# GNN message kernel: part of the source-row gather moved from the GpSimd queue to SP row fetches, with the main loop unrolled by three turns

A Trainium2 kernel in raw Bass, reviewed for correctness before it was run.

## The reference

~~~python
import numpy as np
import jax
import jax.numpy as jnp
def _softmax(x, axis=-1):
    return jax.nn.softmax(x, axis=axis)
def _gelu(x):
    return jax.nn.gelu(x, approximate=True)
def _silu(x):
    return jax.nn.silu(x)
def _sigmoid(x):
    return jax.nn.sigmoid(x)
def _layernorm(x, axis=-1, eps=1e-05):
    m = jnp.mean(x, axis=axis, keepdims=True)
    v = jnp.var(x, axis=axis, keepdims=True)
    return (x - m) / jnp.sqrt(v + eps)
def _scatter_add(tgt, idx, src, axis=0):
    return tgt.at[idx].add(src)
def _segment_sum(src, seg, n):
    return jax.ops.segment_sum(src, seg, n)
kernel_name = 'mk_gnn_resnorm_d1_gnn_r8_602edb'
def setup_inputs(seed: int=0):
    np.random.seed(seed)
    _w = jnp.asarray
    def _rec_inputs():
        import jax
        import jax.numpy as jnp
        _gk = jax.random.key(seed)
        x = -0.0003713 + 1 * jax.random.normal(jax.random.fold_in(_gk, 1), (6250, 128), jnp.float32)
        _s = jax.random.randint(jax.random.fold_in(_gk, 2), (50000,), 0, 6250, jnp.int32)
        _d = jax.random.randint(jax.random.fold_in(_gk, 3), (50000,), 0, 6250, jnp.int32)
        _loop = jnp.arange(6250, dtype=jnp.int32)
        src = jnp.concatenate([_s, _d, _loop])
        dst = jnp.concatenate([_d, _s, _loop])
        _o = jnp.argsort(dst, stable=True)
        src = src[_o]
        dst = dst[_o]
        edge_attr_64 = 0.000102155 + 1.00015 * jax.random.normal(jax.random.fold_in(_gk, 11), (106250, 64), jnp.float32)
        edge_weight = jax.random.uniform(jax.random.fold_in(_gk, 13), (106250,), jnp.float32, 0.0, 0.999999)
        return (x, src, dst, edge_attr_64, edge_weight)
    x, src, dst, edge_attr_64, edge_weight = _rec_inputs()
    def _L0_gnn_setup():
        import jax, jax.numpy as jnp
        import numpy as np
        N_NODES = 12500
        N_EDGES = 62500
        IN_CH = 128
        EDGE_CH = 64
        def _glorot(key, shape):
            fan_in, fan_out = (shape[0], shape[1])
            lim = (6.0 / (fan_in + fan_out)) ** 0.5
            return jax.random.uniform(key, shape, jnp.float32, -lim, lim)
        key = jax.random.key(seed)
        ks = jax.random.split(key, 14)
        x = jax.random.normal(ks[0], (N_NODES, IN_CH), jnp.float32)
        edge_index = jax.random.randint(ks[1], (2, N_EDGES), 0, N_NODES, jnp.int64)
        edge_attr = jax.random.normal(ks[2], (N_EDGES, EDGE_CH), jnp.float32)
        timestamps = jax.random.uniform(ks[3], (N_EDGES,), jnp.float32)
        We1 = _glorot(ks[4], (EDGE_CH, 2 * EDGE_CH))
        be1 = jnp.zeros((2 * EDGE_CH,), jnp.float32)
        We2 = _glorot(ks[5], (2 * EDGE_CH, IN_CH))
        be2 = jnp.zeros((IN_CH,), jnp.float32)
        Wt = _glorot(ks[6], (1, IN_CH))
        bt = jnp.zeros((IN_CH,), jnp.float32)
        Wn1 = _glorot(ks[7], (2 * IN_CH, IN_CH))
        bn1 = jnp.zeros((IN_CH,), jnp.float32)
        Wn2 = _glorot(ks[8], (IN_CH, IN_CH))
        bn2 = jnp.zeros((IN_CH,), jnp.float32)
        return {'x': x, 'edge_index': edge_index, 'edge_attr': edge_attr, 'timestamps': timestamps, 'We1': We1, 'be1': be1, 'We2': We2, 'be2': be2, 'Wt': Wt, 'bt': bt, 'Wn1': Wn1, 'bn1': bn1, 'Wn2': Wn2, 'bn2': bn2}
    _L0_gnn_all = _L0_gnn_setup()
    _L0_gnn_in = {k: v for k, v in _L0_gnn_all.items() if k in ('We1', 'be1', 'We2', 'be2', 'Wt', 'bt', 'Wn1', 'bn1', 'Wn2', 'bn2')}
    del _L0_gnn_all
    return {'x': x, 'src': src, 'dst': dst, 'edge_attr_64': edge_attr_64, 'edge_weight': edge_weight, 'L0_gnn_We1': _L0_gnn_in['We1'], 'L0_gnn_be1': _L0_gnn_in['be1'], 'L0_gnn_We2': _L0_gnn_in['We2'], 'L0_gnn_be2': _L0_gnn_in['be2'], 'L0_gnn_Wt': _L0_gnn_in['Wt'], 'L0_gnn_bt': _L0_gnn_in['bt'], 'L0_gnn_Wn1': _L0_gnn_in['Wn1'], 'L0_gnn_bn1': _L0_gnn_in['bn1'], 'L0_gnn_Wn2': _L0_gnn_in['Wn2'], 'L0_gnn_bn2': _L0_gnn_in['bn2']}
def reference(x, src, dst, edge_attr_64, edge_weight, L0_gnn_We1, L0_gnn_be1, L0_gnn_We2, L0_gnn_be2, L0_gnn_Wt, L0_gnn_bt, L0_gnn_Wn1, L0_gnn_bn1, L0_gnn_Wn2, L0_gnn_bn2):
    import jax
    import jax.numpy as jnp
    def _L0_gnn_ref(x, edge_index, edge_attr, timestamps, We1, be1, We2, be2, Wt, bt, Wn1, bn1, Wn2, bn2):
        import jax, jax.numpy as jnp
        import numpy as np
        N_NODES = 12500
        N_EDGES = 62500
        IN_CH = 128
        EDGE_CH = 64
        def _glorot(key, shape):
            fan_in, fan_out = (shape[0], shape[1])
            lim = (6.0 / (fan_in + fan_out)) ** 0.5
            return jax.random.uniform(key, shape, jnp.float32, -lim, lim)
        ts = timestamps[:, None]
        ef = jax.nn.relu(edge_attr @ We1 + be1) @ We2 + be2
        tw = jax.nn.sigmoid(ts @ Wt + bt)
        ef = ef * tw
        row, col = (edge_index[0], edge_index[1])
        combined = jnp.concatenate([x[row], ef], axis=1)
        msg = jax.nn.relu(combined @ Wn1 + bn1) @ Wn2 + bn2
        out = jax.ops.segment_sum(msg, col, num_segments=x.shape[0])
        return out + x
    edge_index = jnp.stack([src, dst])
    x = _layernorm(x + _L0_gnn_ref(x, edge_index, edge_attr_64, edge_weight, L0_gnn_We1, L0_gnn_be1, L0_gnn_We2, L0_gnn_be2, L0_gnn_Wt, L0_gnn_bt, L0_gnn_Wn1, L0_gnn_bn1, L0_gnn_Wn2, L0_gnn_bn2), axis=-1)
    return x
_drawn_inputs = setup_inputs
def setup_inputs(seed=0):
    import zlib
    import numpy as np
    out = dict(_drawn_inputs(seed))
    spreads = {'L0_gnn_be1': (0.0, 0.1),
     'L0_gnn_be2': (0.0, 0.1),
     'L0_gnn_bt': (0.0, 0.678),
     'L0_gnn_bn1': (0.0, 0.1),
     'L0_gnn_bn2': (0.0, 0.1)}
    factors = {'edge_weight': 8.0, 'L0_gnn_Wt': 7.903}
    for name, (base, spread) in spreads.items():
        noise = np.random.default_rng([zlib.crc32(name.encode()), seed]).standard_normal(out[name].shape)
        drawn = base * np.exp(spread * noise) if base else spread * noise
        out[name] = jnp.asarray(drawn.astype(out[name].dtype))
    for name, factor in factors.items():
        out[name] = (out[name] * factor).astype(out[name].dtype)
    return out
~~~

## The kernel before

This version passed the check below.

Parts that the change does not touch are left out, as marked.

~~~python
from contextlib import ExitStack
import concourse.bass as bass
from concourse import mybir
ALU = mybir.AluOpType
ACT = mybir.ActivationFunctionType
AX_X = mybir.AxisListType.X
F32 = mybir.dt.float32
BF16 = mybir.dt.bfloat16
I32 = mybir.dt.int32
DVE_ENGINE = mybir.EngineType.DVE
PE_ENGINE = mybir.EngineType.PE
ACT_ENGINE = mybir.EngineType.Activation
P = 128
TILES = 4
GE = TILES * P
SG = 4
SE = SG * GE
W = 64
EPS = 1e-5
NEWTON = 3
NEWTON_START = 0x5f375a86
RSTD_STEPS = 3 + 3 * NEWTON
BT = 4
XCH = 2
RING = 4
PAIR = 2
PE2 = PAIR * GE
EF_LAG, MSG_LAG, H_LAG, SUM_LAG, ADD_LAG, SUPER_LAG = 1, 2, 3, 3, 4, 6
RAW, RAW_BEFORE = 8, 4
ORDER = [0, 2, 1, 3]
SRC_AT, DST_AT = 7, 15
def gnn_kernel(nc, x, src, dst, edge_attr, edge_weight, We1, be1, We2, be2, Wt, bt, Wn1, bn1, Wn2, bn2, out):
    N, C = x.shape
    E, F = edge_attr.shape
    SUPERS = 1 + E // SE
    G = SUPERS * SG
    SHARED = SUPERS * SE - E
    PAIRS = G // PAIR
    BODY = 4
    SLOTS = PAIR * BODY
    TURNS = SUPERS // 2
    SPAN_TABLES = 4
    SUFFIX_STEPS = next(n for n in range(16) if 1 << n >= SUPERS)
    STEPS = PAIRS + SUPER_LAG - 1
    ROWS = [P, G - P]
    BN = BT * P
    FULL = N // BN
    LAST = N - FULL * BN
    BLOCKS = [(P, BT)] * FULL + [(LAST, 1)]
    CHUNKS = FULL // XCH
    JOBS = BLOCKS + [(P, BT)] * RAW_BEFORE
    ZERO = -(-(N + W) // len(BLOCKS))
    assert C == P and F == 64 and E % SE and SUPERS % 2 == 0 and P < G <= 2 * P
    assert FULL % XCH == 0 and 0 < LAST <= P and 0 < SHARED <= GE
    assert TILES * C == BT * C and BT * C == BN and RAW == 2 * SG == SLOTS and RAW_BEFORE == SG
    table = nc.dram_tensor("node_table", (N, C), F32).ap()
    spans_dram = nc.dram_tensor("spans_dram", (G, 2), I32).ap()
    with ExitStack() as ctx:
        def sb(name, shape, dt=F32):
            return ctx.enter_context(nc.sbuf_tensor(name, shape, dt))
        def psum(name, shape):
            return ctx.enter_context(nc.psum_tensor(name, shape, F32))
        def sem(name):
            return ctx.enter_context(nc.semaphore(name))
# ... lines 65 to 69 left out
        wn2 = sb("wn2", [P, C])
        be1_c, be2_c, wt_c, bt_c = (sb(n, [P, 1]) for n in ("be1_c", "be2_c", "wt_c", "bt_c"))
        bn1_all = sb("bn1_all", [P, C])
        bn2_all = sb("bn2_all", [P, C])
        x_sb = sb("x_sb", [P, len(BLOCKS), BT * C])
        staged_own = sb("staged_own", [P, 3, BT * C])
        raw_own = sb("raw_own", [P, RAW - RAW_BEFORE, GE])
        acc = sb("acc", [P, 2, N + W])
        sums, counts = acc[:, 0, :], acc[:, 1, :]
        zero_c = sb("zero_c", [P, 1])
        src_rows = sb("src_rows", [P, 2, GE], I32)
        dst_rows = sb("dst_rows", [P, 2, GE], I32)
        span_f = sb("span_f", [P, 2, 2])
        span_i = sb("span_i", [P, 2, 2], I32)
        src_e = sb("src_e", [P, G, TILES], I32)
        raw_e = sb("raw_e", [P, RAW, TILES], I32)
        dst_e = sb("dst_e", [P, G, TILES])
        dst_more = sb("dst_more", [P, TILES])
        spans = sb("spans", [1, G, 2], I32)
        widths = sb("widths", [1, G])
        widest = sb("widest", [1, SUPERS], I32)
        widest_all = sb("widest_all", [1, 1], I32)
        least_from = sb("least_from", [1, 2, 2 * SUPERS])
        lowest = sb("lowest", [1, SUPERS], I32)
        ea = [sb(f"ea{i}", [P, SG, TILES * F]) for i in range(2)]
        ew = [sb(f"ew{i}", [P, SG, GE]) for i in range(2)]
        eaT = sb("eaT", [P, 2, PAIR * 2 * P])
        h1 = sb("h1", [P, 2, PE2])
        tw = sb("tw", [P, 2, PE2])
        efw = sb("efw", [P, 2, PE2])
        gathered = sb("gathered", [P, SLOTS, GE])
        h = sb("h", [P, SLOTS, GE])
        onehot = sb("onehot", [P, 2, PAIR * TILES, W])
        onehot_more = sb("onehot_more", [P, TILES, W])
        found = sb("found", [P, BODY, PAIR, 2, W])
        hits_more = sb("hits_more", [P, W])
        ids_f = h[:, 0:4, :].rearrange("p (a b) e -> p a b e", a=2)
        table_sb = ([h1[:, b // 2, b % 2 * GE:(b % 2 + 1) * GE] for b in range(RING)] + [tw[:, 0, 0:GE]]
                    + [gathered[:, b, :] for b in range(SLOTS)])
        raw_rows = ([h[:, SLOTS - RAW_BEFORE + g, :] for g in range(RAW_BEFORE)]
                    + [raw_own[:, g, :] for g in range(RAW - RAW_BEFORE)])
# ... lines 111 to 121 left out
        last_sums = [psS[:, 0:W], psT[:, 0:W]]
        xT_banks = [psT[:, :], psS[:, :]]
        table_banks = [psE[:, 0, :], psE[:, 1, :], psM[:, 0, :], psM[:, 1, :]]
        end_banks = [psM[:, 0, 0:C], psM[:, 1, 0:C], psE[:, 1, 0:C], psH[:, 0, 0:C]]
        ids_banks = [psH[:, 0, :], psH[:, 1, :]]
        raw_bank = psS[:, :]
        raw_xT = onehot[:, 1, :, :].rearrange("p t w -> p (t w)")
        wn1_in, weights_in, late_in, src_in, dst_in = (
            sem(n) for n in ("wn1_in", "weights_in", "late_in", "src_in", "dst_in"))
        x_in = [sem(f"x_in{i}") for i in range(CHUNKS + 1)]
        table_out = [sem(f"table_out{i}") for i in range(3)]
        span_out, spans_in = sem("span_out"), sem("spans_in")
        ea_in = [sem(f"ea_in{i}") for i in range(2)]
        ew_in = [sem(f"ew_in{i}") for i in range(2)]
        raw_e_in = [sem(f"raw_e_in{i}") for i in range(3)]
        raw_in = [sem(f"raw_in{i}") for i in range(RAW)]
        gather_in = [sem(f"gather_in{i}") for i in range(BODY)]
        last_gather_in = [sem(f"last_gather_in{i}") for i in range(1 + TILES)]
        y_out = sem("y_out")
        ident_ready, zero_ready, window_ids_ready, tables_zero = (
            sem(n) for n in ("ident_ready", "zero_ready", "window_ids_ready", "tables_zero"))
        xT_ps, xT_ready, table_ps, table_ready = (sem(n) for n in ("xT_ps", "xT_ready", "table_ps", "table_ready"))
        raw_xT_ps, raw_xT_ready, raw_ps, raw_ready = (
            sem(n) for n in ("raw_xT_ps", "raw_xT_ready", "raw_ps", "raw_ready"))
        src_cast, dst_cast, dst_moved = sem("src_cast"), sem("dst_cast"), sem("dst_moved")
        dst_shifted = sem("dst_shifted")
        src_ps, dst_ps, src_e_ready, dst_e_ready = (
            sem(n) for n in ("src_ps", "dst_ps", "src_e_ready", "dst_e_ready"))
        span_found, span_ready, spans_ready = (sem(n) for n in ("span_found", "span_ready", "spans_ready"))
        eaT_ps, eaT_ready, h1_ps, h1_ready, tw_ready = (
            sem(n) for n in ("eaT_ps", "eaT_ready", "h1_ps", "h1_ready", "tw_ready"))
        ef_ps, efw_ready, msg_ps, pre_ready, h_ready = (
            sem(n) for n in ("ef_ps", "efw_ready", "msg_ps", "pre_ready", "h_ready"))
        onehot_ready, hits_ready, last_counted = (sem(n) for n in ("onehot_ready", "hits_ready", "last_counted"))
        sum_ps, sums_ready, acc_added, y_copied = (
            sem(n) for n in ("sum_ps", "sums_ready", "acc_added", "y_copied"))
        last_pre, last_h = sem("last_pre"), sem("last_h")
        more_first, more_onehot, more_moved, more_hits, more_counted, more_sum, more_added = (
            sem(n) for n in ("more_first", "more_onehot", "more_moved", "more_hits", "more_counted", "more_sum",
                             "more_added"))
        staged, lowest_step, mean_var_ready = sem("staged"), sem("lowest_step"), sem("mean_var_ready")
        end_ps, end_y = sem("end_ps"), sem("end_y")
        mean_var = sb("mean_var", [P, BT + 1, 2])
        var, half, rstd, shift = (sb(n, [P, BT + 1]) for n in ("var", "half", "rstd", "shift"))
        bits = sb("bits", [P, BT + 1], I32)
        class Room:
            def __init__(self, name, rows, n, at, free, bank, sums, counts, y, x_at):
# ... lines 169 to 171 left out
                self.y_ps, self.y_ready, self.stats_ready, self.moments_ready = (
                    sem(f"{name}_{what}") for what in ("y_ps", "y_ready", "stats_ready", "moments_ready"))
                self.rstd_step, self.shift_ready, self.y_done = (
                    sem(f"{name}_{what}") for what in ("rstd_step", "shift_ready", "y_done"))
                self.free = free
        def tiled(a):
            return a.rearrange("p (t c) -> p t c", c=C)
        full = Room("full", P, BT, at=slice(0, BT), free=1, bank=psM[:, 0, :], sums=staged_sums, counts=staged_counts, y=y_rows,
                    x_at=lambda b, t, n: x_sb[:, bass.ds(b, 1), t * C:(t + n) * C]
                    .rearrange("p a (t c) -> p (a t) c", c=C))
        last = Room("last", LAST, 1, at=slice(BT, BT + 1), free=0, bank=psE[:, 0, :], sums=sums[:, FULL * BN:N], counts=counts[:, FULL * BN:N],
                    y=tiled(x_sb[0:LAST, FULL, 0:C]), x_at=lambda b, t, n: tiled(x_sb[0:LAST, FULL, t * C:(t + n) * C]))
        block = ctx.enter_context(nc.Block())
        def by_block(a):
            return a[0:FULL * BN].rearrange("(b p t) c -> p b (t c)", p=P, t=BT), a[FULL * BN:N]
        x_blocks, x_last = by_block(x)
        out_blocks, out_last = by_block(out)
        table_blocks, table_last = by_block(table)
        def wait(eng, semaphore, value):
            if not (isinstance(value, int) and value <= 0):
                eng.wait_ge(semaphore, value)
        def wait_table(eng):
            for r, n in enumerate((RING, RING, len(BLOCKS) - 2 * RING)):
                eng.wait_ge(table_out[r], 16 * n)
        def live(i, k, lag):
            return not isinstance(i, int) or 0 <= i * BODY + k - lag < PAIRS
        def upto(n):
            return min(n, PAIRS) if isinstance(n, int) else n
        def super_at(i, k):
            return i * 2 + (k - SUPER_LAG) // 2
        def super_live(i, k):
            return k % 2 == 0 and (not isinstance(i, int) or 0 <= super_at(i, k) < SUPERS)
        def super_place(k):
            return (k - SUPER_LAG) * PAIR % SLOTS
        checked = {}
        def straight_line(eng, step, finish):
            for s in range(STEPS):
                if s == BODY:
                    eng.wait_ge(spans_ready, SPAN_TABLES)
                    eng.nop(nofuse=True)
                step(s // BODY, s % BODY)
                finish(s // BODY, s % BODY)
        def main_loop(eng, engine, step, finish, end, held):
            checked[engine] = False
            for k in range(BODY):
                step(0, k)
            before = dict(held)
            eng.wait_ge(spans_ready, SPAN_TABLES)
            eng.nop(nofuse=True)
            most = nc.values_load(widest_all[0:1, 0:1], engines=(engine,), min_val=0, max_val=N - 1)
            with eng.If(most < W):
                for s in range(BODY, STEPS):
                    step(s // BODY, s % BODY)
                    finish(s // BODY, s % BODY)
                eng.nop(nofuse=True)
                end()
            with eng.Else():
                checked[engine] = True
                held.clear()
                held.update(before)
                for k in range(BODY):
                    step(1, k)
                    finish(1, k)
                held.clear()
                with eng.Fori(2, TURNS) as i:
                    for k in range(BODY):
                        step(i, k)
                        finish(i, k)
                held.clear()
                for s in range(PAIRS, STEPS):
                    step(s // BODY, s % BODY)
                    finish(s // BODY, s % BODY)
                eng.nop(nofuse=True)
                end()
        STAGE, TILE, Y, SCALE, ROWS_AT = 0, 1, 3, 0, 1
        def count_blocks(eng, name):
            blocks = eng.alloc_register(name)
            eng.reg_mov(blocks, 0)
            return blocks
        def lowest_of(engine, i):
            return nc.values_load(lowest[0:1, bass.ds(i * 2 - 2, 1)], engines=(engine,), min_val=0, max_val=N - 1)
        def finish_one(eng, blocks, low, work, last):
            b = eng.snap(blocks, min_val=0, max_val=FULL)
            with eng.If(low - b * BN >= BN):
                work(eng.snap(blocks, min_val=0, max_val=FULL - 1))
                if last:
                    eng.reg_add(blocks, blocks, 1)
        def widest_of(engine, m):
            return nc.values_load(widest[0:1, bass.ds(m, 1)], engines=(engine,), min_val=0, max_val=N - 1)
        def span_of(engine, g):
            return (nc.values_load(spans[0:1, bass.ds(g, 1), 0], engines=(engine,), min_val=0, max_val=N - 1),
                    nc.values_load(spans[0:1, bass.ds(g, 1), 1], engines=(engine,), min_val=0, max_val=N - 1))
        def least_of(engine, g):
            return nc.values_load_multi_w_load_instructions(
                spans[0:1, bass.ds(g, PAIR), 0], engines=(engine,), min_val=0, max_val=N - 1,
                skip_runtime_bounds_check_because="the least of the group's nodes, which the inputs bound")[1]
        def by_group(a):
            return [a[E - SE:E].rearrange("(g e) -> g e", e=GE),
                    a[0:(P - SG) * GE].rearrange("(g e) -> g e", e=GE),
                    a[(P - SG) * GE:(G - SG) * GE].rearrange("(g e) -> g e", e=GE)]
        col, row = "(c a) -> c a", "(a c) -> a c"
        loads_first = [(wn1[:, :, :], Wn1.rearrange("(a k) c -> k a c", k=P)),
                       (bn1_all[:, :], bn1.rearrange(row, a=1).to_broadcast([P, C]))]
        loads_act = [(we1[0:F, :], We1), (we1[F:2 * F, :], We1), (be1_c[:, :], be1.rearrange(col, a=1)),
                     (we2[:, :], We2)]
# ... lines 277 to 279 left out
        N_WEIGHTS = len(loads_act) + len(loads_sp)
        @block.sync
        def _(sp):
            def load_x(c):
                sp.dma_start(x_sb[:, c * XCH:(c + 1) * XCH, :],
                             x_blocks[:, c * XCH:(c + 1) * XCH, :]).then_inc(x_in[c], 16)
            def load_rows(tile, a, landed):
                last, first, second = by_group(a)
                for to, of in ((tile[0:SG, 0, :], last), (tile[SG:P, 0, :], first), (tile[0:ROWS[1], 1, :], second)):
                    sp.dma_start(to, of).then_inc(landed, 16)
            def load_edges(slot, start):
                sp.dma_start(ea[slot][:, :, :],
                             edge_attr[bass.ds(start, SE), :].rearrange("(g p j) f -> p g (j f)", p=P, j=TILES))\
                    .then_inc(ea_in[slot], 16)
            def load_weights_of(slot, start):
                sp.dma_start(ew[slot][:, :, :].rearrange("p g e -> p (g e)"),
                             edge_weight[bass.ds(start, SE)].rearrange("(a e) -> a e", a=1).to_broadcast([P, SE]))\
                    .then_inc(ew_in[slot], 16)
            def load_raw_e(n, a, b):
                part = src[E - SE:E] if a < SG else src[0:SE]
                sp.dma_start(raw_e[:, a:b, :], part.rearrange("(g p j) -> p g j", p=P, j=TILES)
                             [:, a % SG:(b - 1) % SG + 1, :]).then_inc(raw_e_in[n], 16)
            load_raw_e(0, 0, 2)
            for c in range(CHUNKS):
# ... lines 304 to 306 left out
                if c == 3:
                    load_raw_e(2, 4, 8)
                    load_rows(src_rows, src, src_in)
            sp.dma_start(x_sb[0:LAST, FULL, 0:C], x_last).then_inc(x_in[CHUNKS], 16)
            load_rows(dst_rows, dst, dst_in)
            for to, of in loads_sp:
                sp.dma_start(to, of).then_inc(weights_in, 16)
            for b, (rows, n) in enumerate(BLOCKS):
                sp.wait_ge(table_ready, b + 1)
                sp.dma_start(table_blocks[:, b, :] if b < FULL else table_last,
                             table_sb[b][0:rows, 0:n * C]).then_inc(table_out[min(b // RING, 2)], 16)
                if b == RING:
                    load_edges(0, E - SE)
            load_weights_of(0, E - SE)
            sp.wait_ge(span_ready, 2)
            for r in range(2):
                sp.dma_start(spans_dram[r * P:r * P + ROWS[r], :], span_i[0:ROWS[r], r, :]).then_inc(span_out, 16)
            load_edges(1, 0)
            sp.wait_ge(span_out, 32)
            sp.dma_start(spans[:, :, :], spans_dram.rearrange("(a g) k -> a g k", a=1)).then_inc(spans_in, 16)
            for to, of in loads_late:
                sp.dma_start(to, of).then_inc(late_in, 16)
            load_weights_of(1, 0)
            for m in range(2, SUPERS):
                sp.wait_ge(eaT_ps, (m - 1) * 2)
                load_edges(m % 2, (m - 1) * SE)
                sp.wait_ge(tw_ready, (m - 1) * 2)
                load_weights_of(m % 2, (m - 1) * SE)
            sp.wait_ge(last.y_done, 1)
            sp.dma_start(out_last, x_sb[0:LAST, FULL, 0:C]).then_inc(y_out, 16)
        @block.gpsimd
        def _(pool):
            pool.memset(ident[:, :], 0.0).then_inc(ident_ready, 1)
            pool.wait_ge(ident_ready, 1)
            pool.affine_select(out=ident[:, :], in_=ident[:, :], compare_op=ALU.not_equal, fill=1.0,
                               base=0, pattern=[[-1, P]], channel_multiplier=1).then_inc(ident_ready, 1)
            pool.iota(window_ids[:, :], pattern=[[1, W]], base=0, channel_multiplier=0,
                      allow_small_or_imprecise_dtypes=True).then_inc(window_ids_ready, 1)
            pool.memset(zero_c[:, :], 0.0).then_inc(zero_ready, 1)
            def gather_rows(to, rows, index, landed):
                pool.indirect_dma_start(to, None, rows, bass.IndirectOffsetOnAxis(index, 0)).then_inc(landed, 16)
            for g in range(RAW):
                if g % 2 == 0 and g <= SG:
                    pool.wait_ge(raw_e_in[g // 2], 16)
                for t in range(TILES):
                    gather_rows(raw_rows[g][:, t * C:(t + 1) * C], x, raw_e[:, g, ORDER[t]:ORDER[t] + 1], raw_in[g])
            pool.wait_ge(src_e_ready, 2)
            wait_table(pool)
            for p in range(RAW // PAIR, PAIRS):
                if p >= RAW // PAIR + BODY:
                    pool.wait_ge(pre_ready, p - (BODY - 1))
                    pool.nop(nofuse=True)
                for q in range(PAIR):
                    for t in range(TILES):
                        if p < PAIRS - 1:
                            landed = gather_in[p % BODY]
                        else:
                            landed = last_gather_in[0 if q == 0 else 1 + t]
                        gather_rows(gathered[:, p % BODY * PAIR + q, t * C:(t + 1) * C], table,
                                    src_e[:, p * PAIR + q, t:t + 1], landed)
        @block.scalar
        def _(act):
            for to, of in loads_first:
                act.dma_start(to, of).then_inc(wn1_in, 16)
            for to, of in loads_act:
                act.dma_start(to, of).then_inc(weights_in, 16)
            act.wait_ge(zero_ready, 1)
            nc.scalar.activation(shift[:, 0:1], zero_c[:, :], ACT.Sigmoid).then_inc(full.y_done, 1)
            def zero_counts(b):
                at = slice(b * ZERO, min(N + W, (b + 1) * ZERO))
                nc.scalar.activation(counts[:, at], zero_c[:, :].to_broadcast([P, at.stop - at.start]), ACT.Copy)\
                    .then_inc(tables_zero, 1)
            for b, (rows, n) in enumerate(JOBS):
                act.wait_ge(xT_ps, b + 1)
                wait(act, table_ps, b - (RING - 1))
                nc.scalar.activation(xT[:, b % RING, 0:n, 0:rows],
                                     xT_banks[b % 2].rearrange("p (t n) -> p t n", t=BT)[:, 0:n, 0:rows],
                                     ACT.Copy).then_inc(xT_ready, 1)
                if b < len(BLOCKS):
                    zero_counts(b)
            for b in range(2):
# ... lines 388 to 393 left out
            def copy_sums(g, k):
                if g < PAIRS - 1:
                    act.wait_ge(sum_ps, g + 1)
                    nc.scalar.activation(found[:, k % BODY, :, 0, :], pair_sums, ACT.Copy).then_inc(sums_ready, 1)
                    return
                for q in range(PAIR):
                    act.wait_ge(sum_ps, g + 1 + q)
                    nc.scalar.activation(found[:, k % BODY, q, 0, :], last_sums[q], ACT.Copy).then_inc(sums_ready, 1)
            def relu(at):
                return nc.scalar.activation(at, at, ACT.Relu)
            def relu_last(at):
                act.wait_ge(last_pre, 1)
# ... lines 406 to 409 left out
            def copy_raw(n):
                act.wait_ge(raw_xT_ps, n + 1)
                nc.scalar.activation(raw_xT, raw_bank, ACT.Copy).then_inc(raw_xT_ready, 1)
            def step(i, k):
                s = i * BODY + k
                if live(i, k, ADD_LAG):
# ... lines 416 to 420 left out
                if live(i, k, H_LAG):
                    g = s - H_LAG
                    at = g % BODY * PAIR
                    if g < PAIRS - 1:
                        act.wait_ge(pre_ready, g + 1)
                        relu(h[:, at:at + PAIR, :].rearrange("p q e -> p (q e)")).then_inc(h_ready, 1)
                    else:
# ... lines 428 to 467 left out
            def store_block(b):
                act.wait_ge(full.y_done, b * BT + (BT + full.free))
                act.dma_start(out_blocks[:, bass.ds(b, 1), :], x_sb[:, bass.ds(b, 1), :]).then_inc(y_out, 16)
            def finish(i, k):
                if k == ROWS_AT and 2 <= i <= TURNS:
                    finish_one(act, blocks, low["now"], make_block, True)
# ... lines 474 to 476 left out
            with act.If(b < FULL):
# ... lines 478 to 480 left out
                with act.If(b < FULL - 1):
                    with act.Fori(b + 1, FULL) as b:
                        make_block(b)
            act.wait_ge(y_out, 16 * (FULL + 1))
        @block.tensor
        def _(pe):
# ... lines 487 to 492 left out
            def transpose_x(b):
                rows, n = JOBS[b]
                if b >= len(BLOCKS):
                    pe.wait_ge(raw_in[b - len(BLOCKS)], 16 * TILES)
                elif b % XCH == 0:
                    pe.wait_ge(x_in[b // XCH], 16)
# ... lines 499 to 568 left out
            def add_up(to, k, q, t):
                return nc.tensor.matmul(to, h[:, (k - SUM_LAG) % BODY * PAIR + q, t * C:(t + 1) * C],
                                        onehot[:, (k - SUM_LAG) % 2, q * TILES + t, :],
                                        start=(t == 0), stop=(t == TILES - 1))
            def step(i, k):
                s = i * BODY + k
                if checked[PE_ENGINE] and super_live(i, k):
# ... lines 576 to 617 left out
                if live(i, k, EF_LAG):
                    if raw and k == EF_LAG:
                        pe.wait_ge(table_ready, len(JOBS))
                        pe.wait_ge(h1_ready, 1)
                    if isinstance(i, int) and s - EF_LAG == PAIRS - 1:
# ... lines 623 to 645 left out
            def sum_last(k):
                pe.wait_ge(sums_ready, PAIRS - 1)
                for q in range(PAIR):
                    for t in range(TILES):
                        pe.wait_ge(last_h, 1 if q == 0 else 2 + t)
                        mm = add_up(last_sums[q], k, q, t)
                    mm.then_inc(sum_ps, 1)
# ... lines 653 to 659 left out
            def raw_product(n):
# ... lines 661 to 664 left out
                mm.then_inc(raw_ps, 1)
            def finish(i, k):
                pass
            def finish_all(b):
# ... lines 669 to 677 left out
            def end():
# ... lines 679 to 681 left out
                with pe.If(b < FULL):
# ... lines 683 to 691 left out
                    for q in range(BT):
                        nc.tensor.matmul(end_banks[q], full.sums[:, q * P:(q + 1) * P], wn2[:, :],
                                         start=False, stop=True).then_inc(end_ps if q < BT - 1 else full.y_ps, 1)
                    with pe.If(b < FULL - 1):
                        with pe.Fori(b + 1, FULL) as b:
# ... lines 697 to 702 left out
        def _(dve):
# ... lines 704 to 726 left out
            def find_lowest():
# ... lines 728 to 744 left out
                dve.wait_ge(lowest_step, SUFFIX_STEPS + 2)
                nc.vector.tensor_copy(lowest[:, :], least_from[:, SUFFIX_STEPS % 2, 0:SUPERS]).then_inc(spans_ready, 1)
            def ids_part(b):
                if b == 5:
# ... lines 749 to 776 left out
            dve.wait_ge(weights_in, 16 * N_WEIGHTS)
            dve.wait_ge(tables_zero, 1 + len(BLOCKS))
            windows = dve.alloc_register("dve_windows")
            dve.reg_mov(windows, 0)
# ... lines 781 to 791 left out
            def add_at(to, lo, what):
                at = to[:, bass.ds(lo, W)]
                return nc.vector.tensor_tensor(at, at, what, ALU.add)
            def add_found(lo, place, q):
                at = acc[:, :, bass.ds(lo, W)]
                return nc.vector.tensor_tensor(at, at, found[:, place, q, :, :], ALU.add)
            def more_windows(m, s, wide):
                with dve.If(wide >= W):
                    dve.wait_ge(acc_added, upto(s - ADD_LAG) * PAIR)
                    for q in range(SG):
                        lo, hi = span_of(DVE_ENGINE, m * SG + q)
                        with dve.If(hi - lo >= W):
                            dve.reg_add(wide_groups, wide_groups, 1)
                            nc.vector.tensor_scalar(dst_more[:, :], dst_of(m * SG + q), -float(W), None, ALU.add)\
                                .then_inc(more_first, 1)
                            dve.wait_ge(more_first, dve.snap(wide_groups, min_val=1))
                            dve.nop(nofuse=True)
                            with dve.Fori(lo + W, hi + 1, W) as at:
# ... lines 810 to 823 left out
            ahead = {}
            def add_last(lo, place):
                g = G - 1
                dve.wait_ge(acc_added, g)
                add_at(counts, lo, found[:, place, 1, 1, :]).then_inc(last_counted, 1)
                if not checked[DVE_ENGINE]:
                    stage_first_counts()
                dve.wait_ge(sums_ready, PAIRS + 1)
                add_at(sums, lo, found[:, place, 1, 0, :]).then_inc(acc_added, 1)
            def make_pre(to, of, rows):
                return nc.vector.tensor_tensor(to, of, rows, ALU.add)
            def hot(g, k, q):
                find_hits(onehot[:, (k - MSG_LAG) % 2, q * TILES:(q + 1) * TILES, :],
                          dst_e[:, bass.ds(g * PAIR + q, 1), :].rearrange("p a t -> p (a t)")).then_inc(onehot_ready, 1)
            def step(i, k):
                s = i * BODY + k
# ... lines 840 to 851 left out
                if live(i, k, MSG_LAG):
                    g = s - MSG_LAG
                    if isinstance(g, int) and g == 0:
                        dve.wait_ge(dst_e_ready, 2)
                    hot(g, k, 0)
                if live(i, k, ADD_LAG):
                    g = s - ADD_LAG
                    if isinstance(g, int) and g == PAIRS - 1:
                        add_last(lows[1], (k - ADD_LAG) % BODY)
                    else:
                        dve.wait_ge(acc_added, g * PAIR + 1)
                        add_found(lows[1], (k - ADD_LAG) % BODY, 1).then_inc(acc_added, 1)
                if live(i, k, MSG_LAG):
                    g = s - MSG_LAG
                    hot(g, k, 1)
                    dve.wait_ge(onehot_ready, (g + 1) * PAIR)
                    nc.vector.tensor_reduce(
                        found[:, (k - MSG_LAG) % BODY, :, 1, :],
                        onehot[:, (k - MSG_LAG) % 2, :, :].rearrange("p (q t) w -> p q w t", q=PAIR), AX_X, ALU.add)\
                        .then_inc(hits_ready, 1)
                if isinstance(i, int) and s == 0:
                    add_raw_bias(0)
                if live(i, k, MSG_LAG):
                    g = s - MSG_LAG
                    place = (k - MSG_LAG) % BODY
                    at = slice(place * PAIR, (place + 1) * PAIR)
                    dve.wait_ge(msg_ps, g + 1)
                    if isinstance(g, int) and g == PAIRS - 1:
                        pre_last(place * PAIR)
                    else:
                        if isinstance(g, int) and g < RAW // PAIR:
                            rows = raw_pairs[g]
                            if g < RAW_BEFORE // PAIR:
                                dve.wait_ge(table_ready, len(BLOCKS) + (g + 1) * PAIR)
                            else:
                                dve.wait_ge(raw_ready, (g + 1) * PAIR - RAW_BEFORE)
                        else:
                            rows = gathered[:, at, :]
                            dve.wait_ge(gather_in[place], (i - 1 if k < MSG_LAG else i) * (16 * TILES * PAIR))
                        make_pre(h[:, at, :], psM[:, :, :], rows).then_inc(pre_ready, 1)
                if isinstance(i, int) and s == 2:
                    add_raw_bias(2)
                if live(i, k, EF_LAG):
                    g = s - EF_LAG
                    dve.wait_ge(ef_ps, g + 1)
                    if isinstance(i, int) and s < ADD_LAG:
                        dve.wait_ge(tw_ready, g + 1)
                    nc.vector.scalar_tensor_tensor(efw[:, (k - EF_LAG) % 2, :],
                                                   psE[:, :, :].rearrange("p r e -> p (r e)"), be2_c[:, :],
                                                   tw[:, (k - EF_LAG) % 2, :], ALU.add, ALU.mult)\
                        .then_inc(efw_ready, 1)
                if isinstance(i, int) and s == 1:
                    add_raw_bias(1)
                    find_lowest()
                if k < BODY - 1 and live(i, k + 1, ADD_LAG):
                    ahead[k + 1] = least_of(DVE_ENGINE, (s + 1 - ADD_LAG) * PAIR)
            def add_raw_bias(n):
                dve.wait_ge(raw_ps, n + 1)
                add_bias(raw_rows[RAW_BEFORE + n], raw_bank).then_inc(raw_ready, 1)
            def pre_last(at):
                dve.wait_ge(last_gather_in[0], 16 * TILES)
                make_pre(h[:, at, :], psM[:, 0, :], gathered[:, at, :]).then_inc(last_pre, 1)
                for t in range(TILES):
                    of = slice(t * C, (t + 1) * C)
                    dve.wait_ge(last_gather_in[1 + t], 16)
                    make_pre(h[:, at + 1, of], psM[:, 1, of], gathered[:, at + 1, of]).then_inc(last_pre, 1)
            blocks = count_blocks(dve, "dve_blocks")
            def stage_one(b, to, of):
                nc.vector.tensor_copy(to.rearrange("c (t p) -> c t p", t=BT),
                                      of[:, bass.ds(b * BN, BN)].rearrange("c (p t) -> c t p", t=BT))\
                    .then_inc(staged, 1)
            def stage(b):
                stage_one(b, staged_counts, counts)
                stage_one(b, staged_sums, sums)
            def stage_first_counts():
                b = dve.snap(blocks, min_val=0, max_val=FULL)
                with dve.If(b < FULL):
                    dve.wait_ge(last_counted, 1)
                    dve.nop(nofuse=True)
                    stage_one(dve.snap(blocks, min_val=0, max_val=FULL - 1), staged_counts, counts)
            def make_y(room, b, n, product):
                nc.vector.scalar_tensor_tensor(room.y, room.x_at(b, 0, n), 2.0, product,
# ... lines 934 to 983 left out
            low = {}
            def finish(i, k):
                if k == SCALE and not (isinstance(i, int) and not 2 <= i <= TURNS):
                    finish_one(dve, blocks, lowest_of(DVE_ENGINE, i - 1), block_scale, True)
# ... lines 988 to 1049 left out
_INS = ['x', 'src', 'dst', 'edge_attr_64', 'edge_weight', 'L0_gnn_We1', 'L0_gnn_be1', 'L0_gnn_We2', 'L0_gnn_be2',
        'L0_gnn_Wt', 'L0_gnn_bt', 'L0_gnn_Wn1', 'L0_gnn_bn1', 'L0_gnn_Wn2', 'L0_gnn_bn2']
_OUT = ((6250, 128), 'float32')
def kernel(**inputs):
# ... lines 1054 to 1059 left out
    for name in _INS:
        a = _np.ascontiguousarray(inputs[name])
        arrays[f"in_{name}"] = a
        args.append(nc.dram_tensor(f"in_{name}", a.shape, _mybir.dt.from_np(a.dtype), kind="ExternalInput").ap())
    shape, dtype = _OUT
    args.append(nc.dram_tensor("out_y", shape, _mybir.dt.from_np(_np.dtype(dtype)), kind="ExternalOutput").ap())
# ... lines 1066 to 1069 left out
~~~

## The change

The GpSimd queue issues every indirect gather of the node table, so the change takes one 128-row tile out of every third turn away from it. SP reads those source ids from `src_rows` into registers, fetches the rows one by one into a two-slot buffer `fetched`, and copies the tile into `gathered` once its slot is free. The dynamic loop now covers `PERIOD` turns per trip, so that the turn with the lighter gather always sits at a known place. VectorE waits on `gather_few` and `rows_in` for those pairs, and on recounted `gather_in[0]` values for the others.

~~~diff
--- before.py
+++ after.py
@@ -8,8 +8,9 @@
 BF16 = mybir.dt.bfloat16
 I32 = mybir.dt.int32
 DVE_ENGINE = mybir.EngineType.DVE
 PE_ENGINE = mybir.EngineType.PE
+SP_ENGINE = mybir.EngineType.SP
 ACT_ENGINE = mybir.EngineType.Activation
 P = 128
 TILES = 4
 GE = TILES * P
@@ -26,8 +27,9 @@
 PAIR = 2
 PE2 = PAIR * GE
 EF_LAG, MSG_LAG, H_LAG, SUM_LAG, ADD_LAG, SUPER_LAG = 1, 2, 3, 3, 4, 6
 RAW, RAW_BEFORE = 8, 4
+FETCH_SUPERS = 6
 ORDER = [0, 2, 1, 3]
 SRC_AT, DST_AT = 7, 15
 def gnn_kernel(nc, x, src, dst, edge_attr, edge_weight, We1, be1, We2, be2, Wt, bt, Wn1, bn1, Wn2, bn2, out):
     N, C = x.shape
@@ -41,8 +43,11 @@
     TURNS = SUPERS // 2
     SPAN_TABLES = 4
     SUFFIX_STEPS = next(n for n in range(16) if 1 << n >= SUPERS)
     STEPS = PAIRS + SUPER_LAG - 1
+    PERIOD, FIRST = FETCH_SUPERS // 2, 2
+    assert (TURNS - FIRST) % PERIOD == 0
+    FETCHED = [2 * (m + FETCH_SUPERS) for m in range(2, SUPERS - FETCH_SUPERS + 1, FETCH_SUPERS)]
     ROWS = [P, G - P]
     BN = BT * P
     FULL = N // BN
     LAST = N - FULL * BN
@@ -84,8 +89,9 @@
         src_e = sb("src_e", [P, G, TILES], I32)
         raw_e = sb("raw_e", [P, RAW, TILES], I32)
         dst_e = sb("dst_e", [P, G, TILES])
         dst_more = sb("dst_more", [P, TILES])
+        fetched = sb("fetched", [P, 2, C])
         spans = sb("spans", [1, G, 2], I32)
         widths = sb("widths", [1, G])
         widest = sb("widest", [1, SUPERS], I32)
         widest_all = sb("widest_all", [1, 1], I32)
@@ -136,9 +142,10 @@
         raw_e_in = [sem(f"raw_e_in{i}") for i in range(3)]
         raw_in = [sem(f"raw_in{i}") for i in range(RAW)]
         gather_in = [sem(f"gather_in{i}") for i in range(BODY)]
         last_gather_in = [sem(f"last_gather_in{i}") for i in range(1 + TILES)]
-        y_out = sem("y_out")
+        y_out, rows_in, gather_few = (sem(n) for n in ("y_out", "rows_in", "gather_few"))
+        fetched_in = [sem(f"fetched_in{i}") for i in range(2)]
         ident_ready, zero_ready, window_ids_ready, tables_zero = (
             sem(n) for n in ("ident_ready", "zero_ready", "window_ids_ready", "tables_zero"))
         xT_ps, xT_ready, table_ps, table_ready = (sem(n) for n in ("xT_ps", "xT_ready", "table_ps", "table_ready"))
         raw_xT_ps, raw_xT_ready, raw_ps, raw_ready = (
@@ -202,9 +209,9 @@
         def super_live(i, k):
             return k % 2 == 0 and (not isinstance(i, int) or 0 <= super_at(i, k) < SUPERS)
         def super_place(k):
             return (k - SUPER_LAG) * PAIR % SLOTS
-        checked = {}
+        checked, period = {}, {}
         def straight_line(eng, step, finish):
             for s in range(STEPS):
                 if s == BODY:
                     eng.wait_ge(spans_ready, SPAN_TABLES)
@@ -232,12 +239,14 @@
                 for k in range(BODY):
                     step(1, k)
                     finish(1, k)
                 held.clear()
-                with eng.Fori(2, TURNS) as i:
-                    for k in range(BODY):
-                        step(i, k)
-                        finish(i, k)
+                with eng.Fori(0, (TURNS - FIRST) // PERIOD) as n:
+                    for c in range(PERIOD):
+                        period[engine] = n, c
+                        for k in range(BODY):
+                            step(n * PERIOD + (FIRST + c), k)
+                            finish(n * PERIOD + (FIRST + c), k)
                 held.clear()
                 for s in range(PAIRS, STEPS):
                     step(s // BODY, s % BODY)
                     finish(s // BODY, s % BODY)
@@ -326,13 +335,40 @@
             sp.dma_start(spans[:, :, :], spans_dram.rearrange("(a g) k -> a g k", a=1)).then_inc(spans_in, 16)
             for to, of in loads_late:
                 sp.dma_start(to, of).then_inc(late_in, 16)
             load_weights_of(1, 0)
+            def fetch_rows(n, part, parts):
+                g = FETCHED[n] * PAIR + PAIR - 1
+                rows = src_rows[g % P:g % P + 1, g // P, :].rearrange("a (p j) -> a p j", j=TILES)
+                at = [q * P // parts for q in (part, part + 1)]
+                if part == 0 and n > 1:
+                    sp.wait_ge(pre_ready, FETCHED[n - 2] + 1)
+                _, picked = nc.values_load_multi_w_load_instructions(
+                    rows[:, at[0]:at[1], ORDER[TILES - 1]], engines=(SP_ENGINE,), min_val=0, max_val=N - 1,
+                    skip_runtime_bounds_check_because="the sources of the group's edges, which the inputs bound")
+                for p, row in enumerate(picked, at[0]):
+                    sp.dma_start(fetched[p:p + 1, n % 2, :], table[bass.ds(row, 1), :]).then_inc(fetched_in[n % 2], 16)
+            def hand_over(n):
+                p = FETCHED[n]
+                sp.wait_ge(fetched_in[n % 2], 16 * P * (n // 2 + 1))
+                sp.wait_ge(pre_ready, p - (BODY - 1))
+                sp.dma_start(gathered[:, p % BODY * PAIR + PAIR - 1, (TILES - 1) * C:TILES * C], fetched[:, n % 2, :])\
+                    .then_inc(rows_in, 16)
+            wait_table(sp)
             for m in range(2, SUPERS):
+                n, part = (m - 2) // FETCH_SUPERS, (m - 2) % FETCH_SUPERS
                 sp.wait_ge(eaT_ps, (m - 1) * 2)
                 load_edges(m % 2, (m - 1) * SE)
+                if part == 1 and n > 0:
+                    hand_over(n - 1)
+                if n < len(FETCHED):
+                    fetch_rows(n, 2 * part, 2 * FETCH_SUPERS)
                 sp.wait_ge(tw_ready, (m - 1) * 2)
                 load_weights_of(m % 2, (m - 1) * SE)
+                if n < len(FETCHED):
+                    fetch_rows(n, 2 * part + 1, 2 * FETCH_SUPERS)
+            if (SUPERS - 2) // FETCH_SUPERS * FETCH_SUPERS == SUPERS - 2:
+                hand_over(len(FETCHED) - 1)
             sp.wait_ge(last.y_done, 1)
             sp.dma_start(out_last, x_sb[0:LAST, FULL, 0:C]).then_inc(y_out, 16)
         @block.gpsimd
         def _(pool):
@@ -358,13 +394,14 @@
                     pool.nop(nofuse=True)
                 for q in range(PAIR):
                     for t in range(TILES):
                         if p < PAIRS - 1:
-                            landed = gather_in[p % BODY]
+                            landed = gather_few if p in FETCHED else gather_in[p % BODY]
                         else:
                             landed = last_gather_in[0 if q == 0 else 1 + t]
-                        gather_rows(gathered[:, p % BODY * PAIR + q, t * C:(t + 1) * C], table,
-                                    src_e[:, p * PAIR + q, t:t + 1], landed)
+                        if not (p in FETCHED and (q, t) == (PAIR - 1, TILES - 1)):
+                            gather_rows(gathered[:, p % BODY * PAIR + q, t * C:(t + 1) * C], table,
+                                        src_e[:, p * PAIR + q, t:t + 1], landed)
         @block.scalar
         def _(act):
             for to, of in loads_first:
                 act.dma_start(to, of).then_inc(wn1_in, 16)
@@ -886,9 +923,9 @@
                             else:
                                 dve.wait_ge(raw_ready, (g + 1) * PAIR - RAW_BEFORE)
                         else:
                             rows = gathered[:, at, :]
-                            dve.wait_ge(gather_in[place], (i - 1 if k < MSG_LAG else i) * (16 * TILES * PAIR))
+                            wait_rows(i, k, place)
                         make_pre(h[:, at, :], psM[:, :, :], rows).then_inc(pre_ready, 1)
                 if isinstance(i, int) and s == 2:
                     add_raw_bias(2)
                 if live(i, k, EF_LAG):
@@ -904,8 +941,19 @@
                     add_raw_bias(1)
                     find_lowest()
                 if k < BODY - 1 and live(i, k + 1, ADD_LAG):
                     ahead[k + 1] = least_of(DVE_ENGINE, (s + 1 - ADD_LAG) * PAIR)
+            def wait_rows(i, k, place):
+                whole = 16 * TILES * PAIR
+                if place != FETCHED[0] % BODY:
+                    dve.wait_ge(gather_in[place], (i - 1 if k < MSG_LAG else i) * whole)
+                    return
+                n, c = divmod(i - FIRST, PERIOD) if isinstance(i, int) else period[DVE_ENGINE]
+                if c < PERIOD - 1:
+                    dve.wait_ge(gather_in[place], n * ((PERIOD - 1) * whole) + (FIRST + c) * whole)
+                else:
+                    dve.wait_ge(gather_few, n * (whole - 16) + (whole - 16))
+                    dve.wait_ge(rows_in, n * 16 + 16)
             def add_raw_bias(n):
                 dve.wait_ge(raw_ps, n + 1)
                 add_bias(raw_rows[RAW_BEFORE + n], raw_bank).then_inc(raw_ready, 1)
             def pre_last(at):
~~~

## The check

The check is the build for the chip, then a run in the instruction-level simulator with its race detector on. The run must end, and the outputs must be finite and agree with the reference within bounds. The ways it can end:

A. it passes
B. a data race: two accesses to the same memory (SBUF, PSUM or DRAM) that nothing orders, a PSUM bank conflict among them
C. a semaphore race: a wait that different increments can meet, or an increment or clear that is not ordered with a wait and can change what the wait sees
D. deadlock or hang: instructions wait on each other for ever, whether the build finds the cycle, the simulator stops, or the run times out
E. NaN or inf turns up in an output or on the way
F. wrong values: finite, but they differ from the reference by more than the check allows
G. a read of memory that was never written or still holds another tile's data, or an access out of bounds
H. the build refuses the kernel: no space, an operand or instruction that the hardware rules do not allow, or a check of the builder such as low-precision accumulation
I. the chip stops the program with an error

## The review, before the run

**Sizes.** E = 106250 gives SUPERS = 52, G = 208, PAIRS = 104 and TURNS = 26. PERIOD = 3 and FIRST = 2, so the loop makes 8 trips. `FETCHED` is 16, 28, 40, 52, 64, 76, 88, 100, all of place 0.

**SP schedule: safe.** Fetch n runs over m = 2+6n to 7+6n, and all twelve parts run for n = 0..7. `hand_over(n)` runs at m = 6n+9. The last is at m = 51, where `part == 1`. The trailing `if` is false because 48 ≠ 50, so nothing is handed over twice.

**`fetched` and `fetched_in`: safe.** Each fetch adds 16·128. `hand_over(n)` waits `16 * P * (n // 2 + 1)` before fetch n+2 is issued, so the count is exact. Slot reuse waits `pre_ready >= FETCHED[n - 2] + 1`. That follows VectorE's `rows_in` wait, so the copy out has landed.

**Copy into `gathered`: safe.** It waits `pre_ready >= p - (BODY - 1)`, the same guard as the gathers. Pair p+4's gathers wait for `pre_ready >= p + 1`.

**Deadlock: none found.** At m, `hand_over` handles p = 2(m-1) and needs `pre_ready` p-3. VectorE needs no later SP load to reach that value.

**Row indices: consistent.** Group g sits at `src_rows[g % P, g // P]`. Column `ORDER[3]` is 3, and the partition is p, as in the raw path. `wait_table(sp)` orders the table reads. The `src_in` ordering appears to reach SP through `table_ready`, by way of omitted lines.

**Space: tight.** The SBUF tensors come to about 206 KiB per partition. The extra 1 KiB seems to fit the roughly 208 KiB that the Trainium skill's SBUF page leaves usable. Semaphores are below the 256 on the core, of which some are reserved.

**VectorE waits inside the loop: right.** Turns 2 and 3 wait `gather_in[0]` for 256 and 384. Turn 4 waits `gather_few` 112 and `rows_in` 16. Turn 5 waits 512, for pairs 4, 8, 12 and 20. Turn 25 gives n = 7, c = 2, which is pair 100.

**Turn 1: the place of least trust.** `step(1, k)` runs before the loop, and turn 1 also runs in the straight branch. At k = 2, g = 4. `g < RAW // PAIR` is 4 < 4, which is false, so `rows = gathered[:, at, :]` and `wait_rows(1, 2, 0)` is called.

Place 0 equals `FETCHED[0] % BODY`, so the early return is skipped. Then `divmod(i - FIRST, PERIOD)` is `divmod(-1, 3)` = (-1, 2). c = 2 equals `PERIOD - 1`, so the fetched branch is taken. Its waits are `gather_few >= -112 + 112 = 0` and `rows_in >= -16 + 16 = 0`. Both are met at once.

Pair 4 is not in `FETCHED`. GpSimd gathers all eight of its tiles on `gather_in[0]`, and the old code waited 128 there. Now `make_pre` reads `gathered[:, 0:2, :]` while nothing orders it after those DMA writes.

No other wait closes the gap. `msg_ps` comes from TensorE, whose visible waits do not cover the table gathers. `raw_in` covers earlier gathers only. GpSimd issues pairs 4 to 7 without waiting on `pre_ready`. The DMA page of the Trainium skill makes the full completion count the only proof that the data has landed.

There is a second consequence. Pair 8's gathers are released by `pre_ready >= 5`, which no longer implies that pair 4's gathers finished. Two sets of DMA writes to the same slots are therefore unordered too.

The slots are not unwritten, because `table_sb` staged blocks 5 and 6 in `gathered[:, 0:2]`. A late gather gives finite stale rows rather than NaN. A race detector should report the access before the output comparison.

**Zero waits.** `wait_ge` with 0 is legal but useless, so a refusal by the builder is unlikely.

Chances: A 4%, B 86%, C 2%, D 1%, E 0.5%, F 2%, G 0.5%, H 3.5%, I 0.5%.

Forecast: B

## The result

The version failed with a data race.

~~~text
RaceCondition: Single-core race (core 0)
READ(gathered) without proper synchronization with prior op WRITE(gathered) that updates gather_in0 to 16, but this READ only waited on gather_in0 >= 0. The prior op is SDMA packets on SWDGE queue 0 (qPoolDynamic) engines 0,1,2,3,4,5,6,7,8,9,10,11,12,13,14,15 (#32 on engine 0).
Prior Instruction I-7721 :  PL DMACopy out=[dt.float32@gathered_set:[[4096, 128], [1, 128]]] in=[dt.float32@node_table_set:[[128, 6250], [1, 128]], dt.int32@src_e_set+32:[[832, 128], [1, 1]], R[Pool_last_index_7719]] queue=qPoolDynamic mode=Copy oob_is_err=True cce_op=AluOpType.bypass single_packet=False ant_dge_precooked=False  update:S[gather_in0]+=16
Current Instruction I-21856 : DVE TensorTensor wait:S[rows_in]>=0 out=[dt.float32@h_set:[[4096, 128], [1, 1024]]] in=[dt.float32@psM_set:[[1024, 128], [1, 1024]], dt.float32@gathered_set:[[4096, 128], [1, 1024]]] op=AluOpType.add  update:S[pre_ready]++1
~~~

## The repair

A later version passed the same check. Against the failing version:

~~~diff
--- before.py
+++ after.py
@@ -941,19 +941,19 @@
                     add_raw_bias(1)
                     find_lowest()
                 if k < BODY - 1 and live(i, k + 1, ADD_LAG):
                     ahead[k + 1] = least_of(DVE_ENGINE, (s + 1 - ADD_LAG) * PAIR)
             def wait_rows(i, k, place):
                 whole = 16 * TILES * PAIR
                 if place != FETCHED[0] % BODY:
                     dve.wait_ge(gather_in[place], (i - 1 if k < MSG_LAG else i) * whole)
                     return
-                n, c = divmod(i - FIRST, PERIOD) if isinstance(i, int) else period[DVE_ENGINE]
+                n, c = period[DVE_ENGINE] if not isinstance(i, int) else divmod(i - FIRST, PERIOD) if i >= FIRST else (0, -1)
                 if c < PERIOD - 1:
                     dve.wait_ge(gather_in[place], n * ((PERIOD - 1) * whole) + (FIRST + c) * whole)
                 else:
                     dve.wait_ge(gather_few, n * (whole - 16) + (whole - 16))
                     dve.wait_ge(rows_in, n * 16 + 16)
             def add_raw_bias(n):
                 dve.wait_ge(raw_ps, n + 1)
                 add_bias(raw_rows[RAW_BEFORE + n], raw_bank).then_inc(raw_ready, 1)
             def pre_last(at):
~~~

## Why

**The fault.** `wait_rows` serves every place-0 pair that reads `gathered`, but its turn arithmetic is valid only from turn `FIRST` = 2 on:

`n, c = divmod(i - FIRST, PERIOD) if isinstance(i, int) else period[DVE_ENGINE]`

Turn 1 also calls it. At `step(1, 2)`, s = 6 and g = 4. Since `g < RAW // PAIR` is 4 < 4, VectorE takes `rows = gathered[:, at, :]` and calls `wait_rows(1, 2, 0)`. Place 0 is `FETCHED[0] % BODY` (16 % 4), so the early return is skipped.

Python's `divmod(-1, 3)` is (-1, 2). With c = 2 = `PERIOD - 1`, the code takes the branch meant for pairs whose last tile SP fetches:

- `gather_few`: -1 · 112 + 112 = 0
- `rows_in`: -1 · 16 + 16 = 0

Both waits are already met. The wait that was needed, `gather_in[0] >= 128`, is never emitted. The old line computed it as `(i - 1 if k < MSG_LAG else i) * (16 * TILES * PAIR)` with i = 1 and k = 2.

**The message.** The threshold of 0 is the visible mark of the fault. `wait:S[rows_in]>=0` follows from n·16 + 16 only when n = -1, which means turn 1.

The prior write reads its index at `src_e_set+32` in rows of 832 = 208 · 4 elements. That is group 8, tile 0: pair 4, q = 0, t = 0. It writes 128 columns at the start of `gathered` and takes `gather_in0` to 16, the first increment of that semaphore. This agrees with pair 4 being the first pair GpSimd gathers from the table and with pair 4 not being in `FETCHED`.

The reader takes 1024 columns from the same start, the two place-0 slots. It had waited only for `gather_in0 >= 0`, so the checker had no edge from the DMA to the read.

**A second consequence.** Pair 8's gathers into the same slots are released by `pre_ready >= 5`. In the failing version that value no longer implies that pair 4's gathers have landed. The tool stopped at the read and did not report this.

**The repair.** One line changes. For an integer turn below `FIRST` it sets (n, c) = (0, -1). Then c < `PERIOD - 1`, and the wait is 0 · 256 + (2 - 1) · 128 = 128 on `gather_in[0]`. That is the old value and exactly the eight gathers of pair 4.

This cures the fault. The read now follows the full completion count, and `pre_ready` reaches 5 only after it, so pair 8's gathers are ordered again as well. Turn 0 never reaches `wait_rows`, because its pairs 0 and 1 take the raw path. Turns 2 and up, and the dynamic loop, compute what they computed before.

The repair leaves the rest of the change alone: `fetch_rows`, `hand_over`, `fetched_in`, the `PERIOD` loop and the skipped gathers in `pool`. The passing run shows that the check accepts them as they stand. An engine takes one branch of `If(most < W)` in a run, and nothing printed shows that the `PERIOD` loop in `Else` was executed.

**Not settled.** Turn 1 is built both in the `If(most < W)` branch and in `Else`, with the same integer 1. The message does not say which branch was executing. Whether the output values would have been wrong in the failing run is not shown either, since the run stopped at the race.

## On a chip

It could do harm: VectorE may add whatever is in `gathered` before pair 4's rows land, and by the code that slot earlier held staged table blocks, so the result would be finite and wrong with no error. This rests on the code and on the Trainium skill's "DMA: Bandwidth & Descriptors", which lets only the full completion count mean that data has landed. How often the gathers would lose the race on a chip is not shown.

## The review in hindsight

The review was right in both letter and cause. The deciding step was to evaluate the new helper at the turn outside the loop it was written for: "`divmod(i - FIRST, PERIOD)` is `divmod(-1, 3)` = (-1, 2)". It then carried both numbers to their thresholds, "`rows_in >= -16 + 16 = 0`", which is the value the tool printed.

Two further steps closed the case. It checked that g = 4 fails `g < RAW // PAIR`, so turn 1 does read `gathered`. It also checked that GpSimd gathers all eight tiles of pair 4 on `gather_in[0]`, so neither of the zero waits could stand in for the lost one.

It predicted that the race detector would report the access before the output comparison, and the run bore that out.

## What to carry to other kernels

When a loop is unrolled into a longer period, evaluate each recomputed semaphore threshold for the peeled turns before and after the loop, not only for the trips inside it. A floor division on an index below the loop's start gives a negative quotient and a legal-looking remainder, which can select the wrong branch. A `wait_ge` whose threshold comes to 0 orders nothing. Compare each new threshold with the old formula at every turn up to which no producer of that semaphore changed, and at later turns recount the increments that the semaphore has received.
